# A change to a kernel

A Trainium2 kernel in raw Bass. Each change is traced through the code before it is run; then its result is given, and at the end why.

## The inputs

From the reference program:

~~~python
kernel_name = 'mk_gps_d1_gnn_r8_82fce6'
~~~

The reference program's inputs, by name, type and shape:

~~~text
x: float32 [6250, 256]
src: int32 [106250]
dst: int32 [106250]
edge_attr_16: float32 [106250, 16]
L0_gnn_W1: float32 [256, 256]
L0_gnn_att_src1: float32 [8, 32]
L0_gnn_att_dst1: float32 [8, 32]
L0_gnn_W_e1: float32 [16, 256]
L0_gnn_att_e1: float32 [8, 32]
L0_gnn_b1: float32 [256]
L0_gnn_W2: float32 [256, 256]
L0_gnn_att_src2: float32 [8, 32]
L0_gnn_att_dst2: float32 [8, 32]
L0_gnn_W_e2: float32 [16, 256]
L0_gnn_att_e2: float32 [8, 32]
L0_gnn_b2: float32 [256]
L0_mix_W_qkv: float32 [256, 768]
L0_mix_b_qkv: float32 [768]
L0_mix_W_out: float32 [256, 256]
L0_mix_b_out: float32 [256]
L0_ffn_router_w1: float32 [256, 128]
L0_ffn_router_b1: float32 [128]
L0_ffn_router_w2: float32 [128, 6]
L0_ffn_router_b2: float32 [6]
L0_ffn_expert_w1: float32 [6, 256, 256]
L0_ffn_expert_b1: float32 [6, 256]
L0_ffn_expert_w2: float32 [6, 256, 256]
L0_ffn_expert_b2: float32 [6, 256]
L0_ffn_expert_w3: float32 [6, 256, 256]
L0_ffn_expert_b3: float32 [6, 256]
~~~

## The kernel

This version passes the check below. Parts that the changes do not touch are left out, as marked.

~~~python
from contextlib import ExitStack
import numpy as np
import concourse.bass as bass
from concourse import mybir
F32 = mybir.dt.float32
BF16 = mybir.dt.bfloat16
I32 = mybir.dt.int32
U32 = mybir.dt.uint32
ALU = mybir.AluOpType
ACT = mybir.ActivationFunctionType
AX = mybir.AxisListType
P = 128
N = 6250
E = 106250
F = 256
H = 8
C = F // H
D_EDGE = 16
NEXP = 6
NB = 50
NP = NB * P
GT = P // H
NG = -(-E // (P * GT))
T = NG * GT
EP = T * P
ROW = F + 2 * H
NPC = 3 * H
TW = F + H + NPC // 2
L = 2 * T
NFIX = -(-T // P)
# ... lines 31 to 37 left out
TH = (N - NEXP) // P + NEXP
# ... lines 39 to 49 left out
def build(nc, x, src_t, dst_t, dst_g, first_row, last_row, fix_t, fix_next, edge_b, W1, W2, att, we, cols, Wqkv, bqkv, Wout, rw1, rb1, rw2, rb2, ew1, eb1, ew2, eb2, ew3, eb3, out):
    with ExitStack() as top:
        def sb(name, shape, dt=F32, ctx=top):
            return ctx.enter_context(nc.sbuf_tensor(name, shape, dt))
# ... lines 54 to 57 left out
        table = [nc.dram_tensor(f"table{l}", (NP + l * NFIX * P, TW), F32).ap() for l in range(2)]
        node = nc.dram_tensor("node", (NP + NFIX * P, MW), F32).ap()
        rel_rows = nc.dram_tensor("rel_rows", (T, P), BF16).ap()
        marks = nc.dram_tensor("marks", (NG, GT, H, 2 * WIN), BF16).ap()
        turned_x = nc.dram_tensor("turned_x", (NCH, P, 2, CH), F32).ap()
        squares = nc.dram_tensor("squares", (NP, F), F32).ap()
        base = nc.dram_tensor("base", (NP, F), F32).ap()
        ident = sb("ident", [P, P])
        acc = sb("acc", [P, 2, NP])
# ... lines 67 to 73 stand in the diff
        islast = sb("islast", [P, T])
        first_sb = sb("first_sb", [1, T], I32)
        row_iota = sb("row_iota", [P, P])
        pcolf = sb("pcolf", [P, 1])
        pfar = sb("pfar", [P, 1])
        block_sb = sb("block_sb", [1, T], I32)
        fix_rows = sb("fix_rows", [P, NFIX], I32)
        fix_put = sb("fix_put", [P, NFIX], I32)
        hsel = sb("hsel", [P, 2, P])
        wext = sb("wext", [P, 2, 2, ROW])
        wedge = sb("wedge", [P, 2, H, H])
        gbias = sb("gbias", [P, 2, 2])
        wkq = sb("wkq", [P, 2, 2 * F])
        bkq = sb("bkq", [P, 2 * F])
# ... lines 88 to 94 stand in the diff
        negm = sb("negm", [P, NB])
        colw = sb("colw", [P, NB, 2])
        kx = sb("kx", [P, 2, F])
        ksums = sb("ksums", [P, 6])
        qs = sb("qs", [P, 4, NB])
        first(nc, sb, pb, sem, locals())
        for layer in range(2):
            edges(nc, sb, pb, sem, locals())
            if layer == 0:
                join(nc, sb, pb, sem, locals())
        mid = nc.dram_tensor("mid", (NP, MW), F32).ap()
# ... lines 106 to 111 left out
        who = sb("who", [P, TT], I32)
        owner = sb("owner", [1, TT + 6], I32)
        dispatch(nc, sb, pb, sem, locals())
        experts(nc, sb, pb, sem, locals())
def pieces_of(eng, row, high, rest):
    exact, parts = row[..., F + H:ROW], row[..., F + H:TW].bitcast(BF16)
# ... lines 118 to 120 left out
    eng.drain()
    eng.tensor_copy(parts[..., H:2 * H], rest)
    eng.tensor_copy(parts[..., 0:H], high)
    eng.drain()
# ... lines 125 to 131 stand in the diff
    x, table, turned_x, marks, rel_rows = v["x"], v["table"][0], v["turned_x"], v["marks"], v["rel_rows"]
    NGQ = NG // 4
    with ExitStack() as ctx:
        def tmp(name, shape, dt=F32):
            return sb("t_" + name, shape, dt, ctx)
# ... lines 137 to 142 left out
        row = tmp("row", [P, RR, 2, TW])
# ... lines 144 to 151 left out
        cols = tmp("cols", [P, 8])
# ... lines 153 to 262 left out
        def _(vec):
# ... lines 264 to 290 left out
            def distances():
# ... lines 292 to 301 left out
                nc.vector.scalar_tensor_tensor(fixf[:, 1], fixf[:, 2], float(NP), fixf[:, 1], ALU.add, ALU.mult)
# ... lines 303 to 306 left out
                nc.vector.tensor_tensor(rel[:], dst_sb[:], first_b[:], ALU.subtract).then_inc(s["rel"], 1)
                nc.vector.tensor_tensor(islast[:], dst_sb[:], last_b[:], ALU.is_equal)
            def limits():
                nc.vector.memset(begins[:], 1.0)
                vec.drain()
                nc.vector.tensor_tensor(begins[:, 1:L:2], first_b[:], last_b[:], ALU.not_equal)
                nc.vector.tensor_tensor(begins[:, 2:L:2], first_b[:, 1:T], last_b[:, 0:T - 1], ALU.not_equal)
# ... lines 314 to 320 stand in the diff
                nc.vector.memset(mk[:, :, 1, P:P + 1], 0.0)
                nc.vector.tensor_tensor(mk[:, :, 1, 1:P], dg[:, :, 1:P], dg[:, :, 0:P - 1], ALU.is_equal)
                vec.drain()
# ... lines 324 to 327 left out
            def edge_scores():
                for l, j in ((0, 0), (1, 3)):
                    nc.vector.tensor_tensor(prod[:, 0, :], we[:, l, :], att[:, j, :], ALU.mult)
                    vec.drain()
                    nc.vector.tensor_reduce(we_h[:, l, :], prod[:, 0, :].rearrange("p (h c) -> p h c", c=C), AX.X, ALU.add)
# ... lines 333 to 377 left out
            pieces = {4: distances, 5: limits, 6: limits_of_sums, 7: group_marks, 9: second_scores, 10: edge_scores,
# ... lines 379 to 412 left out
        def _(act):
# ... lines 414 to 426 left out
            def rows(n):
# ... lines 428 to 446 left out
        def _(pe):
# ... lines 448 to 467 left out
            def distances():
                pe.wait_ge(s["rel"], 1)
# ... lines 470 to 481 left out
            def products():
# ... lines 483 to 489 left out
                for a in range(2):
                    for b in range(2):
                        last = nc.tensor.matmul(late[0][:, F + a:F + a + 1], wo[:, b, a * P:a * P + P], cols[:, 6 + b:7 + b],
# ... lines 493 to 503 left out
                    products()
            row_products(NCH - 1)
def edges(nc, sb, pb, sem, v):
# ... lines 507 to 524 stand in the diff
        hot = tmp("hot", [P, RH, 4, P])
        hotT = tmp("hotT", [P, 4, 2, 4, P], BF16)
        relb = tmp("relb", [P, 2, GT, P], BF16)
        mark = tmp("mark", [P, 2, 2, WIN], BF16)
        xT = tmp("xT", [P, 2, 2, P])
        xr = tmp("xr", [P, 2, F])
        if layer == 0:
            xc = tmp("xc", [P, F])
# ... lines 533 to 539 stand in the diff
            kcols = tmp("kcols", [P, NB, 4])
            inv = tmp("inv", [P, 2])
        else:
# ... lines 543 to 559 stand in the diff
        turned_al = ps_al[:, NPC * GT:NPC * GT + P]
# ... lines 561 to 571 stand in the diff
        s_on = sem(f"e{layer}_on", ctx)
        ctx.callback(clear_semaphores, nc, [*s.values(), s_on])
        block = ctx.enter_context(nc.Block())
        @block.sync
        def _(sp):
            def fetch(g, q, i):
                sp.wait_ge(s["scores"], g + 1)
                sp.dma_start(relb[:, q], v["rel_rows"][bass.ds(g * GT, GT), :].unsqueeze(0).broadcast_to((P, GT, P))
                             ).then_inc(s[f"rel{q}"], 16)
                sp.dma_start(eattr[:, q], v["edge_b"][:, bass.ds(g * 2, 2), :]).then_inc(s[f"eattr{q}"], 16)
            def fetch_marks(g, q):
                if not isinstance(g, int) or g >= 2:
                    sp.wait_ge(s["prob"], g - 1)
                sp.dma_start(mark[:, q], marks[bass.ds(g, 1)].rearrange("a k h e -> (a k h) e").rearrange("p (m e) -> p m e", m=2)
# ... lines 586 to 590 left out
            for g in range(4):
                step(g, g % 2, g // 2)
                if g == 0:
                    sp.dma_start(dst_score[:], table[0:NP, F + H:TW].rearrange("(b p) f -> p b f", p=P)).then_inc(s["pieces"], 16)
            for i in range(2, NG // 2):
                for q in range(2):
                    step(2 * i + q, q, i)
            fetch_marks(NG - 1, 1)
# ... lines 599 to 626 stand in the diff
                    else:
                        vec.wait_ge(s["scores"], g + 2)
                for far, number in enumerate((v["pcolf"], v["pfar"])):
                    op = nc.vector.tensor_scalar(hotT[:, r, far], relb[:, q, 4 * r:4 * r + 4, :], number[:, 0:1], None,
                                                 ALU.is_equal)
                op.then_inc(s["hotT"], 1)
            def message(g, q, k):
                if k == 0:
                    vec.wait_ge(s["probT"], g + 1)
                if k % 2 == 0:
# ... lines 637 to 653 stand in the diff
                    vec.drain()
                nc.vector.scalar_tensor_tensor(lr[:], al[:], 0.2, al[:], ALU.mult, ALU.max).then_inc(s["leaky"], 1)
            def highest(g, q, i):
                vec.wait_ge(s[f"mark{q}"], 16 * i + 16)
                vec.wait_ge(s["turned"], g + 1)
                nc.vector.tensor_tensor_scan(peak[:], mark[:, q, 0, 0:P], turned_al, -BIG, ALU.add, ALU.max)
                vec.drain()
            def less_highest(g, q):
                nc.vector.tensor_tensor_scan(seg[:, ::-1], mark[:, q, 0, 1:P + 1][:, ::-1], peak[:, ::-1], -BIG, ALU.add, ALU.max)
                vec.drain()
                nc.vector.tensor_tensor(less[:], turned_al, seg[:], ALU.subtract).then_inc(s["less"], 1)
                nc.vector.tensor_copy(ends[:, bass.ds(g, 1), :, 0:1].rearrange("p a b c -> p (a b c)"), seg[:, 0:P:P - 1])
# ... lines 666 to 670 left out
            def whole(g, q):
                nc.vector.tensor_tensor_scan(tot[:, ::-1], mark[:, q, 0, 1:P + 1][:, ::-1], run[q][:, ::-1], -BIG, ALU.add, ALU.max)
                vec.drain()
                nc.vector.tensor_copy(ends[:, bass.ds(g, 1), :, 1:2].rearrange("p a b c -> p (a b c)"), tot[:, 0:P:P - 1])
                nc.vector.tensor_single_scalar(run[q], tot[:], 1e-16, ALU.add)
# ... lines 676 to 679 left out
            def probability(g, q):
                if not isinstance(g, int) or g > 0:
                    vec.wait_ge(s["probT"], g)
                nc.vector.tensor_tensor(prob[:], ex[q], seg[:], ALU.mult).then_inc(s["prob"], 1)
# ... lines 684 to 690 stand in the diff
                nc.vector.tensor_single_scalar(k2s[:], k2s[:], EPS_DIV, ALU.add)
                vec.drain()
                nc.vector.reciprocal(inv[:, 0:1], k2s[:])
                vec.drain()
                nc.vector.tensor_tensor(inv[:, 1:2], inv[:, 0:1], rstd[:, bass.ds(g, 1)], ALU.mult).then_inc(s["inv"], 1)
            def keys_sums():
                vec.wait_ge(s["cols"], NB + 1)
                nc.vector.tensor_reduce(ksums[:, 0:4], kcols[:].rearrange("p g c -> p c g"), AX.X, ALU.add)
            def mixed(g, q, i):
# ... lines 700 to 705 left out
                nc.vector.scalar_tensor_tensor(base[:, q], ps_b[:, F:2 * F], qs[:, 3, bass.ds(g, 1)], base[:, q],
                                               ALU.mult, ALU.add).then_inc(s["base"], 1)
            def scales():
# ... lines 709 to 719 left out
                nc.vector.tensor_tensor(ksums[:, 0:2], ksums[:, 0:2], inv[:], ALU.mult).then_inc(s["kxs"], 1)
            def key_values():
                vec.wait_ge(s["kv"], 1)
                for a in range(2):
                    op = nc.vector.scalar_tensor_tensor(kvw[:, a, :], bvwk[:], ksums[:, a:a + 1], ps_b[:, a * F:a * F + F],
                                                        ALU.mult, ALU.add)
                op.then_inc(s["kvw"], 1)
            def step(g, q, i, softmax=True, ahead=True):
                n, p = g + 1, 1 - q
                block_too = not isinstance(g, int) or g < NB
                for k in range(GT):
                    message(g, q, k)
                    if layer == 0 and 0 < g <= NB:
                        if k == 5:
                            keys_centred(g - 1)
                        if k == 13:
# ... lines 736 to 774 stand in the diff
            whole(0, 0)
# ... lines 776 to 782 stand in the diff
                step(2 * i, 0, i)
                step(2 * i + 1, 1, i)
            step(NG - 2, 0, NG // 2 - 1, ahead=False)
            step(NG - 1, 1, NG // 2 - 1, softmax=False, ahead=False)
            if layer == 0:
                keys_sums()
        @block.scalar
        def _(act):
            first = [act.alloc_register(f"e{layer}_act{k}") for k in range(GT)]
            def exps(g, q):
                act.wait_ge(s["less"], g + 1)
                nc.scalar.activation(ex[q], less[:], ACT.Exp).then_inc(s["ex"], 1)
            def windows(g, k, at):
                pair = 8 * g + k // 2
                act.wait_ge(s["sum"], pair + 9)
                for e in range(2):
                    act.wait_ge(s["window"], 16 * g + k + e + 1)
                    nc.scalar.activation(acc[:, :, bass.ds(at[k + e], P)], ps_sum[pair % 3][:, e], ACT.Copy).then_inc(s["window"], 1)
# ... lines 801 to 803 left out
            def fetch_block(g, q, i):
                if not isinstance(g, int) or g >= 2:
                    act.wait_ge(s["kq" if layer == 0 else "base"], g - 1 if layer == 0 else g)
                    if layer == 0:
                        act.wait_ge(s["xc"], g)
                act.dma_start(xT[:, q], turned_x[bass.ds(i, 1), :, :, q * P:q * P + P].rearrange("a p b n -> (a p) b n")
                             ).then_inc(s[f"xT{q}"], 16)
                act.dma_start(xr[:, q], x[bass.ds(g * P, P), :]).then_inc(s[f"x{q}"], 16)
                if layer == 1:
                    act.dma_start(q2[:, q], squares[bass.ds(g * P, P), :]).then_inc(s[f"q2{q}"], 16)
            def store_block(g, q):
                if layer == 0:
                    act.wait_ge(s["q2"], g + 1)
                    act.dma_start(squares[bass.ds(g * P, P), :], q2[:, q]).then_inc(s[f"qo{q}"], 16)
                else:
                    act.wait_ge(s["base"], g + 2)
                    act.dma_start(base_rows[bass.ds(g * P, P), :], base[:, q]).then_inc(s[f"bo{q}"], 16)
            def rows_centred(g, q, i):
                act.wait_ge(s[f"x{q}"], 16 * i + 16)
                act.wait_ge(s["kx"], g + 1)
                nc.scalar.activation(xc[:], xr[:, q], ACT.Identity, bias=negm[:, bass.ds(g, 1)]).then_inc(s["xc"], 1)
            def columns(g):
                act.wait_ge(s["kx"], g + 2)
                nc.scalar.activation(kcols[:, bass.ds(g, 1), :].rearrange("p a b -> p (a b)"), ps_a[:, 0:4], ACT.Copy
                                     ).then_inc(s["cols"], 1)
            def block_squares(g, q, i):
                act.wait_ge(s["kqc"], g + 1)
                nc.scalar.activation(k2[:], kq[:, F:2 * F], ACT.Square, accum_out=k2s[:]).then_inc(s["k2"], 1)
                if not isinstance(g, int) or g >= 2:
# ... lines 833 to 839 stand in the diff
                nc.scalar.activation(k4[:], k2[:], ACT.Square, scale=inv[:, 0:1]).then_inc(s["k2r"], 1)
            def squares_turned(g):
                act.wait_ge(s["q2T"], g + 1)
                nc.scalar.activation(q2T[:], ps_a[:, 0:2 * P].rearrange("p (a n) -> p a n", a=2), ACT.Copy).then_inc(s["q2c"], 1)
            def step(g, q, i, softmax=True):
                act.reg_load(first, first_sb[0:1, bass.ds(g * GT, GT)])
                at = [act.snap(first[k], min_val=0, max_val=N) for k in range(GT)]
                block_too = not isinstance(g, int) or g < NB
                for k in range(GT):
                    if k % 2 == 0:
                        windows(g, k, at)
                    if layer == 0:
# ... lines 852 to 861 left out
                    else:
                        if k == 7 and 0 < g <= NB:
                            store_block(g - 1, 1 - q)
                        if k == 11 and block_too:
# ... lines 866 to 881 stand in the diff
                step(2 * i, 0, i)
                step(2 * i + 1, 1, i)
            for g in range(NG - 4, NG - 1):
                step(g, g % 2, g // 2)
            step(NG - 1, 1, NG // 2 - 1, softmax=False)
            if layer == 0:
                act.wait_ge(s["kx"], NB + 1)
                nc.scalar.activation(kx[:], ps_b[:].rearrange("p (a f) -> p a f", a=2), ACT.Copy)
            for q in range(2):
                act.wait_ge(s[("qo" if layer == 0 else "bo") + str(q)], 16 * NB // 2)
        @block.tensor
        def _(pe):
            at_block = [pe.alloc_register(f"e{layer}_pe{k}") for k in range(GT)]
            def scores(g, q, r, i):
                if r == 0:
                    if not isinstance(g, int) or g > 0:
                        pe.wait_ge(s["less"], g)
                    pe.wait_ge(s["pieces"], 16)
                    pe.wait_ge(s[f"eattr{q}"], 16 * i + 16)
                    for a in range(2):
                        nc.tensor.matmul(parts_al[:, H * a:H * a + H, 0:H], eattr[:, q, a, :],
                                         wedge[:, layer], start=(a == 0), stop=False,
                                         skip_group_check=True)
                    pe.reg_load(at_block, v["block_sb"][0:1, bass.ds(g * GT, GT)])
                pe.wait_ge(s["hotT"], 4 * g + r + 1)
                for k in range(4):
                    m = 4 * r + k
                    b = pe.snap(at_block[m], min_val=0, max_val=N // P)
                    for far in range(2):
                        op = nc.tensor.matmul(parts_al[:, m, :], hotT[:, r, far, k, :],
                                              pieces[:, bass.ds(b + far, 1), :].rearrange("p a c -> p (a c)"), start=False,
                                              stop=(r == 3 and k == 3 and far == 1), skip_group_check=True)
                op.then_inc(s["scores" if r == 3 else "part"], 1)
            def turn_alpha(g):
                pe.wait_ge(s["leaky"], g + 1)
                nc.tensor.transpose(turned_al, lr[:], ident[:]).then_inc(s["turned"], 1)
            def turn_prob(g, q):
                pe.wait_ge(s["prob"], g + 1)
# ... lines 920 to 926 stand in the diff
                        op = nc.tensor.matmul(ps_sum[pair % 3][:, e, a], msg[:, (16 * g + k + e) % RM, a * P:a * P + P],
                                              hot[:, (4 * g + k // 4) % RH, (k + e) % 4], start=(e == 0 and a == 0), stop=True,
                                              skip_group_check=True)
                op.then_inc(s["sum"], 1)
            def keys(g, q, i):
                pe.wait_ge(s[f"xT{q}"], 16 * i + 16)
                if g > 0:
                    pe.wait_ge(s["kqc"], g)
                    pe.wait_ge(s["cols"], g)
                for a in range(2):
                    op = nc.tensor.matmul(ps_a[:], xT[:, q, a, :], wkq[:, a, :], start=(a == 0), stop=(a == 1))
                op.then_inc(s["kq"], 1)
            def key_sums(g):
                pe.wait_ge(s["xc"], g + 2)
                pe.wait_ge(s["k2r"], g + 1)
                pe.wait_ge(s["kqc"], min(g + 2, NB))
# ... lines 943 to 950 left out
                op.then_inc(s["kx"], 1)
            def turn_squares(g, q, i):
                pe.wait_ge(s[f"q2{q}"], 16 * i + 16)
# ... lines 954 to 957 left out
            def mix(g, q, i):
# ... lines 959 to 964 left out
                for a in range(2):
                    op = nc.tensor.matmul(ps_b[:, F:2 * F], q2T[:, a, :], kvw[:, a, :], start=(a == 0), stop=(a == 1),
                                          skip_group_check=True)
                op.then_inc(s["mix"], 1)
            def step(g, q, i, softmax=True, ahead=True):
                n, p, m, j = g + 1, 1 - q, g + 2, i + 1
                block_too = not isinstance(g, int) or g < NB
                for k in range(GT):
                    if k % 2 == 1:
                        totals(g, k - 1)
                    if layer == 0:
# ... lines 976 to 978 left out
                            keys(g, q, i)
                    elif block_too:
                        if k == 5:
# ... lines 982 to 993 stand in the diff
            pe.sem_inc(s["sum"], 8)
            pe.sem_inc(s["scores"], 2)
            if layer == 0:
                pe.sem_inc(s["cols"], 1)
                pe.wait_ge(s["xc"], 1)
                for a in range(2):
                    op = nc.tensor.matmul(ps_b[:, a * F:a * F + F], ident[:], xc[:], start=(a == 0), stop=False, skip_group_check=True)
                op.then_inc(s["kx"], 1)
            else:
                pe.sem_inc(s["q2c"], 1)
                pe.sem_inc(s["base"], 1)
                pe.wait_ge(s["kxs"], 1)
                for b in range(2):
                    for a in range(2):
                        op = nc.tensor.transpose(ps_a[:, b * F + a * P:b * F + a * P + P], kxs[:, a, b * P:b * P + P], ident[:])
                op.then_inc(s["kxT"], 1)
            ahead_of_all(0, 4)
            turn_alpha(0)
            if layer == 1:
                pe.wait_ge(s["kxc"], 1)
                for a in range(2):
                    for b in range(2):
                        op = nc.tensor.matmul(ps_b[:, a * F:a * F + F], kxT[:, b, a * P:a * P + P], vw[:, b, :],
                                              start=(b == 0), stop=(b == 1))
# ... lines 1018 to 1023 stand in the diff
            step(1, 1, 0)
            for i in range(1, NG // 2 - 1):
                step(2 * i, 0, i)
                step(2 * i + 1, 1, i)
            step(NG - 2, 0, NG // 2 - 1, ahead=False)
            step(NG - 1, 1, NG // 2 - 1, softmax=False, ahead=False)
# ... lines 1030 to 1041 stand in the diff
        top = tmp("top", [H, L])
        ex, weight = fwd, mx
        inv = tmp("inv", [H, T])
        a = tmp("a", [P, L])
        b = tmp("b", [P, 2, L])
# ... lines 1047 to 1049 left out
        row = tmp("row", [P, RR, 2, TW])
        fix = tmp("fix", [P, NFIX, TW])
# ... lines 1052 to 1074 left out
        def _(pool):
            ksums, qs, cst = v["ksums"], v["qs"], v["cst"]
# ... lines 1077 to 1088 left out
            for f in range(NFIX):
                n = min(P, T - f * P)
                pool.wait_ge(s["fixs"], 1 + (f == NFIX - 1))
                nc.gpsimd.indirect_dma_start(
                    out=result, out_offset=bass.IndirectOffsetOnAxis(ap=fix_put[0:n, f:f + 1], axis=0),
                    in_=fix[0:n, f, :], in_offset=None).then_inc(s["put"], 16)
            pool.wait_ge(s["put"], 16 * NFIX)
        @block.tensor
        def _(pe):
# ... lines 1098 to 1117 left out
            pe.sem_inc(s["row"], 2)
# ... lines 1119 to 1135 left out
            pe.wait_ge(s["inv"], 1)
# ... lines 1137 to 1142 left out
            for f in range(NFIX):
# ... lines 1144 to 1146 left out
                slot, k = divmod(f % 4, 2)
# ... lines 1148 to 1155 left out
        def _(act):
# ... lines 1157 to 1170 left out
            def rows(n, q, i):
# ... lines 1172 to 1181 left out
            act.sem_inc(s["on"], 1)
            act.sem_inc(s["rowc"], 2)
# ... lines 1184 to 1188 left out
            act.wait_ge(s["less"], 1)
# ... lines 1190 to 1192 left out
            rows(NCH - 1, 0, ROUNDS)
# ... lines 1194 to 1197 left out
            for f in range(NFIX):
                n = min(P, T - f * P)
                slot, k = divmod(f % 4, 2)
                act.wait_ge(s["fix"], f + 1)
# ... lines 1202 to 1207 stand in the diff
            nc.vector.tensor_tensor_scan(top[:, ::-1], sep[0:H, 1:L + 1][:, ::-1], fwd[:, ::-1], -BIG, ALU.add, ALU.max)
            vec.drain()
            nc.vector.tensor_tensor(top[:], mx[:], top[:], ALU.subtract).then_inc(s["less"], 1)
# ... lines 1211 to 1214 left out
            nc.vector.tensor_tensor(weight[:, 1:L:2], weight[:, 1:L:2], begins[0:H, 1:L:2], ALU.mult).then_inc(s["weight"], 1)
            vec.wait_ge(s["weight"], 1)
            nc.vector.tensor_tensor_scan(fwd[:], same[0:H, 0:L], weight[:], 0.0, ALU.mult, ALU.add)
            vec.drain()
            nc.vector.tensor_single_scalar(inv[:], fwd[:, 0:L:2], 1e-16, ALU.add)
            vec.drain()
            nc.vector.reciprocal(inv[:], inv[:]).then_inc(s["inv"], 1)
            for half in range(2):
# ... lines 1223 to 1229 left out
                nc.vector.tensor_tensor_scan(b[:, half], same[:, 0:L], a[:], 0.0, ALU.mult, ALU.add)
# ... lines 1231 to 1240 left out
            vec.wait_ge(s["fixc"], NFIX)
            pieces_of(nc.vector, fix[0:n, f], fix_high[0:n, f], fix_rest[0:n, f]).then_inc(s["fixs"], 1)
def last_join(nc, sb, pb, sem, v):
# ... lines 1244 to 1250 stand in the diff
    SHARED = 12
    FIXED = [("fix", j) for j in range(-(-NFIX // 2))]
    ORDER = [("row", c) for c in range(AT)] + FIXED + [("row", c) for c in range(AT, NCH)]
    NS = len(ORDER)
    KEEP = NEXP + 1
# ... lines 1256 to 1261 stand in the diff
        top = tmp("top", [H, L])
        ex, weight, inv = fwd, mx, sm[:, 0:T]
        a = tmp("a", [P, L])
        b = tmp("b", [P, 2, L])
# ... lines 1266 to 1274 left out
        at_i = tmp("at_i", [P, NFIX], I32)
        at = tmp("at", [P, 3, NFIX])
# ... lines 1277 to 1309 left out
        def _(sp):
            def fetch(c):
# ... lines 1312 to 1314 left out
                sp.dma_start(row[:, c % RX, :, F:2 * F], base[c * CH:c * CH + CH, :].rearrange("(b p) f -> p b f", p=P)
                             ).then_inc(s[f"part{c % RX}"], 16)
# ... lines 1317 to 1328 left out
        def _(pool):
            for f in range(NFIX):
                n = min(P, T - f * P)
                nc.gpsimd.indirect_dma_start(
                    out=fix[0:n, f, F:2 * F], out_offset=None, in_=base,
                    in_offset=bass.IndirectOffsetOnAxis(ap=fix_rows[0:n, f:f + 1], axis=0)).then_inc(s["fix_part"], 16)
# ... lines 1335 to 1343 left out
            for m in range(NS):
                kind, c = ORDER[m]
                pool.wait_ge(s["rowc"], m + 1)
                if kind == "row":
                    pool.wait_ge(s[f"part{c % RX}"], 16 * (c // RX) + 16)
                else:
                    pool.wait_ge(s["fix_part"], 16 * NFIX)
                rows = place(m)
                nc.gpsimd.tensor_tensor(rows[:, :, 0:F], rows[:, :, 0:F], rows[:, :, F:2 * F], ALU.add).then_inc(s["sum"], 1)
# ... lines 1353 to 1356 left out
        def _(pe):
# ... lines 1358 to 1366 left out
            def spread(j):
# ... lines 1368 to 1374 left out
                else:
                    pe.wait_ge(s["inv"], 1)
# ... lines 1377 to 1416 left out
            def logit(m):
# ... lines 1418 to 1422 left out
                for k in range(blocks):
                    at = (2 * c + k) * NEXP
# ... lines 1425 to 1455 left out
        def _(act):
# ... lines 1457 to 1475 left out
            def rows(m):
# ... lines 1477 to 1481 left out
                nc.scalar.activation(place(m)[:, :, 0:F], ps_row[0:n, 0:blocks * F].rearrange("p (k f) -> p k f", k=blocks),
                                     ACT.Copy).then_inc(s["rowc"], 1)
# ... lines 1484 to 1502 left out
            for m in range(NS + 4):
# ... lines 1504 to 1507 left out
                if m == 0:
                    act.wait_ge(s["less"], 1)
# ... lines 1510 to 1522 left out
        def _(vec):
            def lanes_of_fixed():
                nc.vector.tensor_single_scalar(at_i[:], fix_put[:], P - 1, ALU.bitwise_and)
                vec.drain()
                nc.vector.tensor_copy(at[:, 0], at_i[:])
                nc.vector.tensor_copy(at[:, 1], fix_put[:])
                vec.drain()
                nc.vector.tensor_tensor(at[:, 2], at[:, 1], at[:, 0], ALU.subtract)
                vec.drain()
                nc.vector.tensor_single_scalar(at[:, 1], at[:, 2], 1.0 / P, ALU.mult)
                nc.vector.memset(of_fix[:], 1.0)
                vec.drain()
                for f in range(NFIX):
# ... lines 1536 to 1541 stand in the diff
                nc.vector.tensor_tensor_scan(top[:, ::-1], sep[0:H, 1:L + 1][:, ::-1], fwd[:, ::-1], -BIG, ALU.add, ALU.max)
                vec.drain()
                nc.vector.tensor_tensor(top[:], mx[:], top[:], ALU.subtract).then_inc(s["less"], 1)
            def weights():
# ... lines 1546 to 1549 left out
                nc.vector.tensor_tensor(weight[:, 1:L:2], weight[:, 1:L:2], begins[0:H, 1:L:2], ALU.mult).then_inc(s["weight"], 1)
            def denominators():
                vec.wait_ge(s["weight"], 1)
                nc.vector.tensor_tensor_scan(top[:], same[0:H, 0:L], weight[:], 0.0, ALU.mult, ALU.add)
                vec.drain()
            def inverses():
                nc.vector.tensor_single_scalar(inv, top[:, 0:L:2], 1e-16, ALU.add)
                vec.drain()
                nc.vector.reciprocal(inv, inv).then_inc(s["inv"], 1)
# ... lines 1559 to 1570 left out
            def whole():
# ... lines 1572 to 1578 left out
                vec.sem_inc(s["total"], 1)
# ... lines 1580 to 1590 left out
            def moments(m):
                n, blocks = lanes(m)
                vec.wait_ge(s["sum"], m + 1)
# ... lines 1594 to 1645 left out
def dispatch(nc, sb, pb, sem, v):
    row_iota, logits, node, fix, fix_put = v["row_iota"], v["logits"], v["node"], v["fix"], v["fix_put"]
    who, owner = v["who"], v["owner"]
    RING = 3
    NQ = -(-NR // 4)
    with ExitStack() as ctx:
        def tmp(name, shape, dt=F32):
            return sb("d_" + name, shape, dt, ctx)
        prob = tmp("prob", [P, NB, NEXP])
# ... lines 1655 to 1692 left out
        s_iota, s_less, s_ex, s_gap, s_e, s_sel, s_ps, s_hot, s_scaled, s_used, s_who, s_weight, s_stored, s_in, s_put = (
            sem("d_" + n, ctx) for n in ("iota", "less", "ex", "gap", "e", "sel", "ps", "hot", "scaled", "used", "who",
# ... lines 1695 to 1699 left out
        def _(sp):
# ... lines 1701 to 1704 left out
            sp.dma_start(node[0:NP].rearrange("(b p) f -> p b f", p=P)[:, :, 2 * F:MW], weight[:]).then_inc(s_stored, 16)
# ... lines 1706 to 1708 left out
        def _(pool):
# ... lines 1710 to 1714 left out
            for f in range(NFIX):
                n = min(P, T - f * P)
                nc.gpsimd.indirect_dma_start(
                    out=node, out_offset=bass.IndirectOffsetOnAxis(ap=fix_put[0:n, f:f + 1], axis=0),
                    in_=fix[0:n, f, :], in_offset=None).then_inc(s_put, 16)
            pool.wait_ge(s_put, 16 * NFIX)
        @block.scalar
        def _(act):
            act.wait_ge(s_less, 1)
            nc.scalar.activation(prob[:], logits[:], ACT.Exp).then_inc(s_ex, 1)
# ... lines 1725 to 1758 left out
        def _(vec):
# ... lines 1760 to 1858 left out
            for c in range(NQ):
                n, q, at = of_chunk(c), c % RING, 4 * c
# ... lines 1861 to 1889 left out
def experts(nc, sb, pb, sem, v):
# ... lines 1891 to 1895 left out
    with ExitStack() as ctx:
        def tmp(name, shape, dt=F32):
            return sb("x_" + name, shape, dt, ctx)
# ... lines 1899 to 1915 left out
        def _(sp):
            sp.wait_ge(s["on"], 1)
            for to, width in ((mid, MW), (out, F)):
                sp.dma_start(to[NP - P:NP, :], z[:, 0, 0:width]).then_inc(s["pad"], 16)
                sp.dma_start(to[N:NP - P, :], z[0:NP - P - N, 0, 0:width]).then_inc(s["pad"], 16)
        @block.gpsimd
        def _(pool):
            nc.gpsimd.memset(z[:, 0, :], 0.0).then_inc(s["on"], 1)
            def fetch(t, of):
# ... lines 1925 to 1927 left out
                nc.gpsimd.indirect_dma_start(
                    out=y[:, u, :], out_offset=None, in_=of,
                    in_offset=bass.IndirectOffsetOnAxis(ap=who[:, t:t + 1], axis=0)).then_inc(s[f"y{u}"], 16)
            def fetch_sums(t):
                nc.gpsimd.indirect_dma_start(
                    out=z[:, t - TH, :], out_offset=None, in_=mid,
                    in_offset=bass.IndirectOffsetOnAxis(ap=who[:, t:t + 1], axis=0)).then_inc(s[f"z{t - TH}"], 16)
            def store(t):
# ... lines 1936 to 1939 left out
                if t < TH:
                    nc.gpsimd.indirect_dma_start(
                        out=mid, out_offset=bass.IndirectOffsetOnAxis(ap=who[:, t:t + 1], axis=0),
                        in_=y[:, u, :], in_offset=None, bounds_check=N - 1, oob_is_err=False).then_inc(s[f"put{u}"], 16)
                else:
                    nc.gpsimd.indirect_dma_start(
                        out=out, out_offset=bass.IndirectOffsetOnAxis(ap=who[:, t:t + 1], axis=0),
                        in_=y[:, u, 0:F], in_offset=None, bounds_check=N - 1, oob_is_err=False).then_inc(s[f"put{u}"], 16)
# ... lines 1948 to 1961 left out
        def _(act):
            regs = [act.alloc_register(f"x_act{k}") for k in range(RY)]
            act.sem_inc(s["ytc"], 2)
            act.sem_inc(s["h1c"], 2)
# ... lines 1966 to 1984 left out
        def _(vec):
            regs = [vec.alloc_register(f"x_vec{k}") for k in range(RY + 3)]
            def weights(k, e):
                nc.vector.tensor_copy(w[:, k % 2].rearrange("p m a f -> p m (a f)"),
                                      ew[:, 0:2, bass.ds(e, 1)].rearrange("p m e a f -> p m (e a f)")).then_inc(s["w"], 1)
# ... lines 1990 to 2022 left out
            vec.sem_inc(s["h2c"], 2)
            vec.sem_inc(s["oc"], 2)
# ... lines 2025 to 2031 left out
        def _(pe):
# ... lines 2033 to 2078 left out
            pe.sem_inc(s["h1"], 2)
            pe.sem_inc(s["h2"], 2)
            pe.sem_inc(s["o"], 1)
# ... lines 2082 to 2111 left out
        for part in ("w1", "b1", "w2", "b2") + (("w3", "b3") if to == "e" else ()):
# ... lines 2113 to 2123 left out
~~~

## The check

Each version is built for the chip and then run in the instruction-level simulator with its race detector on. The run must end, and the outputs must be finite and agree with the reference within bounds. A version can fail by a data race, a semaphore race, a deadlock, NaN or inf, wrong values, a read of memory that it has not written, or a refusal by the build. The simulator fills memory that was never written with NaN and refuses most reads of bytes that still belong to an earlier tile.

## Change 1, to the kernel above

~~~diff
--- before.py
+++ after.py
@@ -67,7 +67,6 @@
         ends = sb("ends", [P, NG, 2, 2])
         begins = sb("begins", [P, L + 1], BF16)
         ends_sep = sb("ends_sep", [P, L + 1], BF16)
-        ends_same = sb("ends_same", [P, L + 1], BF16)
         parts = sb("parts", [P, T, 2, 2])
         src_sb = sb("src_sb", [P, T + GT], I32)
         rel = sb("rel", [P, T])
@@ -88,7 +87,6 @@
         vw = sb("vw", [P, 2, F])
         vwi = sb("vwi", [P, 2, F])
         bvwk = sb("bvwk", [P, F])
-        kvw = sb("kvw", [P, 2, F])
         cst = sb("cst", [P, 4])
         mvs = sb("mvs", [P, NB, 2])
         rstd = sb("rstd", [P, NB])
@@ -125,7 +123,7 @@
     return eng.tensor_tensor(parts[..., 2 * H:NPC], rest, parts[..., H:2 * H], ALU.subtract)
 def first(nc, sb, pb, sem, v):
     ident, wext, wedge, gbias, cst = v["ident"], v["wext"], v["wedge"], v["gbias"], v["cst"]
-    begins, ends_sep, ends_same = v["begins"], v["ends_sep"], v["ends_same"]
+    begins, ends_sep = v["begins"], v["ends_sep"]
     src_sb, rel, islast = v["src_sb"], v["rel"], v["islast"]
     row_iota, hsel, wkq, bkq, vw, vwi = (v[k] for k in ("row_iota", "hsel", "wkq", "bkq", "vw", "vwi"))
     mvs, rstd, negm, colw, bvwk = v["mvs"], v["rstd"], v["negm"], v["colw"], v["bvwk"]
@@ -314,7 +312,6 @@
                 vec.drain()
             def limits_of_sums():
                 nc.vector.tensor_single_scalar(ends_sep[:], begins[:], -BIG, ALU.mult)
-                nc.vector.tensor_scalar(ends_same[:], begins[:], -1.0, 1.0, ALU.mult, ALU.add)
             def group_marks():
                 vec.wait_ge(s["marks_in"], 16)
                 nc.vector.memset(mk[:, :, 1, 0:1], 0.0)
@@ -507,18 +504,19 @@
     layer = v["layer"]
     ident, acc, ends = v["ident"], v["acc"], v["ends"]
     x, marks, turned_x, squares, base_rows = v["x"], v["marks"], v["turned_x"], v["squares"], v["base"]
-    wkq, bkq, vw, vwi, kvw, bvwk = (v[k] for k in ("wkq", "bkq", "vw", "vwi", "kvw", "bvwk"))
+    wkq, bkq, vw, vwi, bvwk = (v[k] for k in ("wkq", "bkq", "vw", "vwi", "bvwk"))
     rstd, negm, colw, kx, ksums, qs = (v[k] for k in ("rstd", "negm", "colw", "kx", "ksums", "qs"))
     parts, src_sb, rel, islast = v["parts"], v["src_sb"], v["rel"], v["islast"]
     first_sb, row_iota, wedge = v["first_sb"], v["row_iota"], v["wedge"]
     table = v["table"][layer]
-    RM = 10
-    RH = 5
+    RM = 12
+    RH = 4
+    RT = 5 * GT // 2
     with ExitStack() as ctx:
         def tmp(name, shape, dt=F32):
             return sb(f"e{layer}_{name}", shape, dt, ctx)
-        idx = tmp("idx", [P, 2, GT], I32)
-        rows = [tmp(f"rows{q}", [P, GT, TW]) for q in range(2)]
+        idx = tmp("idx", [P, 3, GT], I32)
+        rows = tmp("rows", [P, RT, TW])
         dst_score = tmp("dst_score", [P, NB, NPC // 2])
         pieces = dst_score[:].bitcast(BF16)
         eattr = tmp("eattr", [P, 2, 2, P])
@@ -533,7 +531,6 @@
             kq = tmp("kq", [P, 2 * F])
             k2 = tmp("k2", [P, F])
             q2 = tmp("q2", [P, 2, F])
-            q4 = tmp("q4", [P, F])
             k2r = tmp("k2r", [P, F])
             k4 = tmp("k4", [P, F])
             k2s = tmp("k2s", [P, 1])
@@ -543,17 +540,16 @@
             q2 = tmp("q2", [P, 2, F])
             q2T = tmp("q2T", [P, 2, P])
             base = tmp("base", [P, 2, F])
-            kxs = tmp("kxs", [P, 2, F])
-            kxT = tmp("kxT", [P, 2, F])
+            kvw = tmp("kvw", [P, 2, F])
             inv = tmp("inv", [P, 2])
         al = tmp("al", [P, P])
-        lr = tmp("lr", [P, P])
         peak = tmp("peak", [P, P])
         seg = tmp("seg", [P, P])
-        less = tmp("less", [P, P])
-        tot = tmp("tot", [P, P])
-        prob = tmp("prob", [P, P])
+        lr = less = al
+        tot = prob = peak
         msg = tmp("msg", [P, RM, F])
+        if layer == 1:
+            kxs, kxT = msg[:, 0:2, :], msg[:, 2:4, :]
         ps_al = pb(f"e{layer}_ps_al", [P, 512], ctx)
         ps_pr = [pb(f"e{layer}_ps_pr{q}", [P, 512], ctx) for q in range(2)]
         parts_al = ps_al[:, 0:NPC * GT].rearrange("p (k x) -> p k x", k=GT)
@@ -561,11 +557,11 @@
         run, ex, iota = ([ps[:, P * c:P * c + P] for ps in ps_pr] for c in (0, 1, 3))
         ps_sum = [pb(f"e{layer}_ps_sum{q}", [P, 2, 2, P], ctx) for q in range(3)]
         ps_a, ps_b = (pb(f"e{layer}_ps_{n}", [P, 512], ctx) for n in "ab")
-        names = ("idx", "rows0", "rows1", "pieces", "eattr0", "eattr1", "rel0", "rel1", "hotT", "part",
+        names = ("idx", "rows0", "rows1", "rows2", "pieces", "eattr0", "eattr1", "rel0", "rel1", "hotT", "part",
                  "scores", "leaky", "turned", "less", "ex", "prob", "probT", "msg", "sum", "window", "taken",
                  "mark0", "mark1", "x0", "x1", "xT0", "xT1")
         if layer == 0:
-            names += ("kq", "kqc", "xc", "k2", "q2", "inv", "k2r", "kx", "cols", "qo0", "qo1")
+            names += ("kq", "kqc", "xc", "k2", "q2", "q4", "inv", "k2r", "kx", "cols", "qo0", "qo1")
         else:
             names += ("q20", "q21", "q2T", "q2c", "mix", "base", "bo0", "bo1", "kxs", "kxT", "kxc", "kv", "kvw")
         s = {n: sem(f"e{layer}_{n}", ctx) for n in names}
@@ -599,28 +595,28 @@
         @block.gpsimd
         def _(pool):
             pool.sem_inc(s_on, 1)
-            def gather(g, q):
+            def gather(g):
                 pool.wait_ge(s["idx"], g + 1)
                 for k in range(GT):
                     pool.wait_ge(s["msg"], 16 * g + k + 1)
                     nc.gpsimd.indirect_dma_start(
-                        out=rows[q][:, k, :], out_offset=None, in_=table[0:NP],
-                        in_offset=bass.IndirectOffsetOnAxis(ap=idx[:, q, k:k + 1], axis=0)).then_inc(s[f"rows{q}"], 16)
-            for i in range(0, NG // 2):
-                for q in range(2):
-                    gather(2 * i + q, q)
+                        out=rows[:, (16 * g + k) % RT, :], out_offset=None, in_=table[0:NP],
+                        in_offset=bass.IndirectOffsetOnAxis(ap=idx[:, g % 3, k:k + 1], axis=0)).then_inc(s[f"rows{g % 3}"], 16)
+            for g in range(NG):
+                gather(g)
         @block.vector
         def _(vec):
             def one_hots(g, r, c):
                 slot = (4 * g + r) % RH
                 if 4 * g + r >= RH:
-                    vec.wait_ge(s["sum"], 8 * g + 2 * r)
+                    vec.wait_ge(s["sum"], 8 * g + 2 * r + 10 - 2 * RH)
                 nc.vector.tensor_copy(hot[:, slot, :, P - 1:P], islast[:, bass.ds(g * GT + 4 * r, 4)].unsqueeze(2))
                 nc.vector.tensor_tensor(hot[:, slot, :, 0:P - 1], iota[c][:, 0:P - 1].unsqueeze(1).broadcast_to((P, 4, P - 1)),
                                         rel[:, bass.ds(g * GT + 4 * r, 4)].unsqueeze(2).broadcast_to((P, 4, P - 1)), ALU.is_equal)
-            def turned_hots(g, q, r, i):
+            def turned_hots(g, r):
+                q = g % 2
                 if r == 0:
-                    vec.wait_ge(s[f"rel{q}"], 16 * i + 16)
+                    vec.wait_ge(s[f"rel{q}"], 16 * (g // 2) + 16)
                 if g > 0:
                     if r < 3:
                         vec.wait_ge(s["part"], 3 * g - 2 + r)
@@ -637,17 +633,20 @@
                     vec.wait_ge(s["sum"], 8 * g + k // 2 + 9 - RM // 2)
                 nc.vector.tensor_tensor(
                     msg[:, (16 * g + k) % RM, :].rearrange("p (h c) -> p h c", c=C),
-                    rows[q][:, k, 0:F].rearrange("p (h c) -> p h c", c=C),
+                    rows[:, (16 * g + k) % RT, 0:F].rearrange("p (h c) -> p h c", c=C),
                     ps_pr[q][:, H * k:H * k + H].unsqueeze(2).broadcast_to((P, H, C)), ALU.mult).then_inc(s["msg"], 1)
-            def indices(g, q):
-                nc.vector.tensor_copy(idx[:, q, :], src_sb[:, bass.ds(g * GT, GT)]).then_inc(s["idx"], 1)
-            def leaky(g, q, i, more=True):
-                vec.wait_ge(s[f"rows{q}"], 256 * i + 256)
-                if more:
-                    indices(g + 2, q)
+            def indices(g):
+                nc.vector.tensor_copy(idx[:, g % 3, :], src_sb[:, bass.ds(g * GT, GT)]).then_inc(s["idx"], 1)
+            def leaky(g):
+                vec.wait_ge(s[f"rows{g % 3}"], 256 * (g // 3) + 256)
+                if g + 3 < NG:
+                    indices(g + 3)
                 vec.wait_ge(s["scores"], g + 3)
                 by_tile = al[:].rearrange("p (k h) -> p k h", h=H)
-                nc.vector.tensor_tensor(by_tile, parts_al[:, :, 0:H], rows[q][:, :, F:F + H], ALU.add)
+                at = 16 * g % RT
+                for k0, k1 in ((0, GT),) if at + GT <= RT else ((0, RT - at), (RT - at, GT)):
+                    slot = (at + k0) % RT
+                    nc.vector.tensor_tensor(by_tile[:, k0:k1], parts_al[:, k0:k1, 0:H], rows[:, slot:slot + k1 - k0, F:F + H], ALU.add)
                 vec.drain()
                 for j in range(1, 3):
                     nc.vector.tensor_tensor(by_tile, parts_al[:, :, j * H:j * H + H], by_tile, ALU.add)
@@ -684,7 +683,7 @@
             def keys_centred(g):
                 vec.wait_ge(s["kq"], g + 1)
                 if g > 0:
-                    vec.wait_ge(s["q2"], g)
+                    vec.wait_ge(s["q4"], g)
                 nc.vector.tensor_tensor(kq[:], ps_a[:], bkq[:], ALU.add).then_inc(s["kqc"], 1)
             def keys_scales(g):
                 vec.wait_ge(s["k2"], g + 1)
@@ -736,39 +735,39 @@
                             keys_scales(g - 1)
                     if layer == 1 and k == 5 and 0 < g <= NB:
                         mixed(g - 1, p, (g - 1) // 2)
-                    if k in (1, 5, 9):
-                        one_hots(g, {1: 1, 5: 2, 9: 3}[k], q)
+                    if k in (1, 4, 8):
+                        one_hots(g, {1: 1, 4: 2, 8: 3}[k], q)
                     if softmax and k == 13:
                         one_hots(n, 0, q)
-                    if ahead and k in (2, 3, 6, 14):
-                        turned_hots(g + 2, q, {2: 0, 3: 1, 6: 2, 14: 3}[k], i + 1)
-                    if softmax and k == 4:
-                        leaky(n, p, i if p == 1 else i + 1, more=ahead)
-                    if softmax and k == 8:
+                    if k in (10, 11, 14, 15) and g + 3 < NG:
+                        turned_hots(g + 3, {10: 0, 11: 1, 14: 2, 15: 3}[k])
+                    if k == 12 and ahead:
+                        leaky(g + 2)
+                    if softmax and k == 2:
                         highest(n, p, i if p == 1 else i + 1)
                         less_highest(n, p)
-                    if softmax and k == 10:
+                    if softmax and k == 5:
                         running(n, p)
-                    if softmax and k == 11:
+                    if softmax and k == 6:
                         whole(n, p)
-                    if softmax and k == 12:
+                    if softmax and k == 7:
                         inverse(p)
                         probability(n, p)
-            vec.sem_inc(s["msg"], 32)
+            vec.sem_inc(s["msg"], RT)
             vec.wait_ge(s_on, 1)
             for c in range(2):
                 nc.vector.tensor_copy(iota[c], row_iota[:])
             vec.drain()
-            indices(0, 0)
-            indices(1, 1)
+            for g in range(3):
+                indices(g)
             if layer == 0:
                 nc.vector.memset(xc[:], 0.0).then_inc(s["xc"], 1)
             else:
                 scales()
             one_hots(0, 0, 1)
             for r in range(4):
-                turned_hots(0, 0, r, 0)
-            leaky(0, 0, 0)
+                turned_hots(0, r)
+            leaky(0)
             highest(0, 0, 0)
             less_highest(0, 0)
             running(0, 0)
@@ -776,7 +775,10 @@
             inverse(0)
             probability(0, 0)
             for r in range(4):
-                turned_hots(1, 1, r, 0)
+                turned_hots(1, r)
+            leaky(1)
+            for r in range(4):
+                turned_hots(2, r)
             if layer == 1:
                 key_values()
             for i in range(0, NG // 2 - 1):
@@ -833,7 +835,7 @@
                     act.wait_ge(s[f"qo{q}"], 16 * i)
                 nc.scalar.activation(q2[:, q], kq[:, 0:F], ACT.Square, accum_out=qs[:, 0, bass.ds(g, 1)]).then_inc(s["q2"], 1)
                 act.wait_ge(s["q2"], g + 1)
-                nc.scalar.activation(q4[:], q2[:, q], ACT.Square, accum_out=qs[:, 1, bass.ds(g, 1)])
+                nc.scalar.activation(kq[:, 0:F], q2[:, q], ACT.Square, accum_out=qs[:, 1, bass.ds(g, 1)]).then_inc(s["q4"], 1)
             def keys_scaled(g):
                 act.wait_ge(s["inv"], g + 1)
                 nc.scalar.activation(k2r[:], k2[:], ACT.Copy, scale=inv[:, 1:2])
@@ -866,16 +868,17 @@
                             squares_turned(g)
                     if k == (12 if layer == 0 else 8) and g + 1 < NB:
                         fetch_block(g + 1, 1 - q, i + q)
-                    if softmax and k == 3:
-                        exps(g + 1, 1 - q)
+                    if k == 13 and g + 2 < NG:
+                        exps(g + 2, q)
             act.sem_inc(s["window"], 1)
             act.sem_inc(s["taken"], 3)
             act.sem_inc(s["ex"], 1)
             fetch_block(0, 0, 0)
             if layer == 1:
                 act.wait_ge(s["kxT"], 1)
-                nc.scalar.activation(kxT[:], ps_a[:].rearrange("p (b c) -> p b c", b=2), ACT.Copy).then_inc(s["kxc"], 1)
+                nc.scalar.activation(kxT, ps_a[:].rearrange("p (b c) -> p b c", b=2), ACT.Copy).then_inc(s["kxc"], 1)
             exps(0, 0)
+            exps(1, 1)
             step(0, 0, 0)
             step(1, 1, 0)
             for i in range(1, NG // 2 - 2):
@@ -920,7 +923,7 @@
                 nc.tensor.transpose(ps_pr[q][:, 0:P], prob[:], ident[:]).then_inc(s["probT"], 1)
             def totals(g, k):
                 pair = 8 * g + k // 2
-                pe.wait_ge(s["msg"], 16 * g + 32 + k + 2)
+                pe.wait_ge(s["msg"], 16 * g + RT + k + 2)
                 pe.wait_ge(s["taken"], pair + 1)
                 for e in range(2):
                     for a in range(2):
@@ -982,12 +985,12 @@
                             turn_squares(g, q, i)
                         if k == 15:
                             mix(g, q, i)
-                    if softmax and k == 4:
-                        turn_alpha(n)
-                    if softmax and k == 12:
+                    if ahead and k in (3, 4, 5, 6):
+                        scores(m, q, k - 3, j)
+                    if ahead and k == 12:
+                        turn_alpha(m)
+                    if softmax and k == 8:
                         turn_prob(n, p)
-                    if ahead and k in (9, 10, 11, 14):
-                        scores(m, q, {9: 0, 10: 1, 11: 2, 14: 3}[k], j)
             def ahead_of_all(g, rounds):
                 for r in range(rounds):
                     scores(g, g, r, 0)
@@ -1018,6 +1021,7 @@
                 op.then_inc(s["kv"], 1)
             turn_prob(0, 0)
             ahead_of_all(1, 4)
+            turn_alpha(1)
             if layer == 1:
                 pe.wait_ge(s["kvw"], 1)
             step(0, 0, 0)
@@ -1030,12 +1034,13 @@
 def join(nc, sb, pb, sem, v):
     acc, ends, parts = v["acc"], v["ends"], v["parts"]
     ident, hsel, wext, gbias, fix_put = v["ident"], v["hsel"], v["wext"], v["gbias"], v["fix_put"]
-    begins, sep, same = v["begins"], v["ends_sep"], v["ends_same"]
+    begins, sep = v["begins"], v["ends_sep"]
     result = v["table"][1]
     Q = L // 4
     with ExitStack() as ctx:
         def tmp(name, shape, dt=F32):
             return sb(f"j_{name}", shape, dt, ctx)
+        same = tmp("same", [P, L], BF16)
         mx = tmp("mx", [H, L])
         sm = tmp("sm", [H, L])
         fwd = tmp("fwd", [H, L])
@@ -1202,6 +1207,8 @@
                 nc.scalar.activation(fix[0:n, f, 0:ROW], ps_row[slot][k][0:n, 0:ROW], ACT.Copy).then_inc(s["fixc"], 1)
         @block.vector
         def _(vec):
+            nc.vector.tensor_scalar(same[:], begins[:, 0:L], -1.0, 1.0, ALU.mult, ALU.add)
+            vec.drain()
             vec.wait_ge(s["picked"], 4)
             nc.vector.tensor_tensor_scan(fwd[:], sep[0:H, 0:L], mx[:], -BIG, ALU.add, ALU.max)
             vec.drain()
@@ -1244,7 +1251,7 @@
     acc, ends, parts, fix, node, base = v["acc"], v["ends"], v["parts"], v["fix"], v["node"], v["base"]
     ident, hsel, gbias, row_iota, cst, logits = v["ident"], v["hsel"], v["gbias"], v["row_iota"], v["cst"], v["logits"]
     fix_rows, fix_put = v["fix_rows"], v["fix_put"]
-    begins, sep, same = v["begins"], v["ends_sep"], v["ends_same"]
+    begins, sep = v["begins"], v["ends_sep"]
     RX = 6
     Q = L // 4
     AT = 16
@@ -1256,6 +1263,7 @@
     with ExitStack() as ctx:
         def tmp(name, shape, dt=F32):
             return sb(f"l_{name}", shape, dt, ctx)
+        same = tmp("same", [P, L], BF16)
         mx = tmp("mx", [H, L])
         sm = tmp("sm", [H, L])
         fwd = tmp("fwd", [H, L])
@@ -1536,6 +1544,7 @@
                     nc.vector.tensor_scalar(in_lane[:, f, :], row_iota[:], at[:, 0, f:f + 1], None, ALU.is_equal)
                     nc.vector.tensor_scalar(in_block[:, f, :], row_iota[:, 0:NB], at[:, 1, f:f + 1], None, ALU.is_equal)
             def peaks():
+                nc.vector.tensor_scalar(same[:], begins[:, 0:L], -1.0, 1.0, ALU.mult, ALU.add)
                 vec.wait_ge(s["picked"], 4)
                 nc.vector.tensor_tensor_scan(fwd[:], sep[0:H, 0:L], mx[:], -BIG, ALU.add, ALU.max)
                 vec.drain()
~~~

### Trace

1. Hunks in order.
 - `ends_same` and the top-level `kvw` go. `first` no longer fills `ends_same`.
 - `edges`: `RM` 10→12, `RH` 5→4, new `RT = 40`, `idx` gets 3 slots, `rows` becomes one ring of 40 tiles.
 - `q4` buffer goes. `kvw` becomes a layer 1 temporary. `lr = less = al`, `tot = prob = peak`. `kxs`/`kxT` lie in `msg` slots 0–3.
 - New semaphores `rows2` and `q4`. New gather indices and changed `one_hots` and `totals` waits.
 - `leaky`, `turned_hots`, `turn_alpha`, `scores` and `exps` move by part of a group.
 - `join`/`last_join`: `same` is a temporary of width L.

2. Sizes: GT=16, NG=52, T=832, L=1664, RT=40, NB=50. The python loops give integer g; the middle loop ends at g=49, then 50 and 51.

3. Gather ring. Tile n waits `msg` >= n+1, and `msg` starts at 40, so message n-40 is complete. Tiles 0–39 start at once; tile 47 needs 48, which is message 7. `leaky(2)` stands at step 0, k=12, after 13 messages, so no cycle. Last group: tile 831 needs message 791 (g=49, k=7), and `leaky(51)` comes at g=49, k=12. The score columns of a slot are read by `leaky`, earlier on VectorE than its message.

4. `rows` semaphores. Group g counts 256*(g//3)+256 on `rows{g%3}`: g=0 256, g=3 512, g=51 4608. Group g+3 needs `indices(g+3)`, issued after the wait for group g, so one group at a time uses a semaphore and the idx slot is free. The split: `at` is 0,16,32,8,24; at 32 the pieces are (0,8) on slots 32–39 and (8,16) on slots 0–7. Correct.

5. `msg` and `hot`. Message n reuses slot n-12, whose pair is n/2-6; `sum` starts at 8, so the needed value is n/2+3, equal to `8*g + k//2 + 9 - 6`. Quad h reuses h-4, last pair 2h-7, needed value 2h+2, equal to `8g+2r+10-8`. Quad (g+1,0) at k=13 needs pair 8g+1, done at PE k=3. Quads 1,2,3 at k=1,4,8 precede messages 4,8,12. `totals` waits 16g+40+k+2, which is messages k and k+1.

6. Turned one-hots. `turned_hots(g+3)` runs at k=10,11,14,15; r<3 waits `part` >= 3(g+3)-2+r, which is `scores(g+2,r)`, at PE k=3..5; r=3 waits for the whole, PE k=6. `relb` of G waits `16*(G//2)+16`; its fetch waits `scores` >= G+1, so group G-2 is through. G=3: rel1 >= 32, fetch waits for scores(1), done in the prologue. The last, G=51, comes at g=48; PE uses it at g=49.

7. Does `al` survive its three roles? `leaky(g+2)` writes it at k=12. `turn_alpha(g+2)` reads it at PE k=12; `less(g+2)` overwrites it only after `highest` waited `turned`. ACT reads it in `exps(g+2)`; the next `leaky(g+3)` comes after `running(g+2)`, whose body is left out but whose scan needs ex, and the `ex` semaphore exists for that. The in-place max is elementwise.

8. Does `peak` survive? `prob(g)` is read by PE `turn_prob(g)`; `highest(g+1)` writes peak at step g, k=2, after `message` at k=0 waited `probT` >= g+1. Within a group peak is consumed by `less_highest` before `whole` writes tot, and tot is read into `ends` and `run[q]` before `probability`. The drains in `inverse` are left out.

9. PSUM bank `ps_al`. `scores(g+2)` waits `less` >= g+2, given at step g, k=2; after that VectorE leaves the bank until `leaky(g+2)` waits for the scores. `turn_alpha` follows `leaky`. No two engines meet.

10. Bank `ps_pr[q]`: ACT now issues `exps(g+2, q)` in step g while VectorE reads messages g from that bank. Is this a collision? It waits `less` >= g+3, given at vector step g+1, k=2. From there VectorE reads bank 1-q (messages g+1, `one_hots(g+1,2,...)`) until `running` at k=5. No overlap. `turn_prob(n,p)` at k=8 writes p while VectorE reads q.

11. Does that ACT wait make a cycle? ACT at k=13 has emptied windows through pair 8g+6, so `taken` is 8g+10 and PE may run pair 8g+9. Vector step g+1, k=2 needs: probT(g+1) from PE k=8, `sum` up to 8g+12 (pair 8g+3), and turned(g+2) from PE k=12. None needs windows(g,14). PE's `totals(g+1,4)` needs it, after the `less` in question. `keys_scales` at k=13 needs ACT `block_squares`; its slot is in left-out lines, and any k up to 13 precedes `exps`. In layer 1 the printed k=7, 8, 11 tasks precede it.

12. Prologue. VectorE: leaky(0), softmax(0), turned_hots(1), leaky(1), turned_hots(2), key_values. PE: scores(0), turn_alpha(0), kv, turn_prob(0), scores(1) after less(0), turn_alpha(1), wait kvw. ACT: kxT, exps(0), exps(1), the latter waiting for vector step 0, k=2, which needs no later ACT work. turned_hots(2) waits part 4..6 and scores 4, given by scores(1). No cycle.

13. `kxs`, `kxT` in `msg`: message(0,0) follows `key_values`, which waits `kv`; PE's kv products come after its transposes of kxs and after reading kxT. All readers are finished.

14. q4: ACT writes kq[:,0:F] after waiting for its own `q2`; `keys_centred(g)` now waits `q4` >= g. ACT's FIFO puts the kq[:,F:2F] read earlier. `key_sums` operands are left out; its printed waits name xc and k2r, not kq contents.

15. `same`: VectorE writes it, drains, then scans read [:,0:L]. In `last_join` the write precedes drains in `peaks`, and `denominators` comes later. `begins` was filled in an earlier block.

16. Space in layer 0: +8832 rows, +64 idx, msg and hot cancel, −3330 ends_same, −2048 kvw, −1024 q4, −2048 aliases: about +450 bytes. Layer 1 shrinks. The total cannot be formed.

17. The riskiest new access is ACT's write of `ex[q]`, closed by `act.wait_ge(s["less"], g + 1)`. Remaining doubt lies in the unseen ACT slots and 450 bytes of layer 0. The forecast is a pass.

Verdict before the run: it passes the check (chance of passing: 80 in 100).

### Result

The version passed the check. It also gave the right result on a Trainium2 chip.

## Why change 1 passed

A near version failed with a data race:

~~~text
RaceCondition: Single-core race (core 0)
WRITE(e0_hot) without proper synchronization with prior op READ(e0_hot) which is PE instruction #4111, but this WRITE is only synchronized with PE instructions through #4109.
Prior Instruction I-37304 :  PE Matmult out=[dt.float32@e0_ps_sum0_set+128:[[512, 128], [1, 128]]] in=[dt.float32@e0_hot_set+1280:[[2048, 128], [1, 128]], dt.float32@e0_msg_set+1664:[[3072, 128], [1, 128]]] start_tensor_calc=False stop_tensor_calc=True tile_size=(128, 128) tile_position=(0, 0) 
Current Instruction I-9801 : DVE TensorCopy wait:S[e0_sum]>=412 out=[dt.float32@e0_hot_set+1151:[[2048, 128], [128, 4]]] in=[dt.float32@islast_set+824:[[832, 128], [1, 4]]] 
~~~

From that version to this one:

~~~diff
--- before.py
+++ after.py
@@ -610,5 +610,5 @@
                 slot = (4 * g + r) % RH
                 if 4 * g + r >= RH:
-                    vec.wait_ge(s["sum"], 8 * g + 2 * r)
+                    vec.wait_ge(s["sum"], 8 * g + 2 * r + 10 - 2 * RH)
                 nc.vector.tensor_copy(hot[:, slot, :, P - 1:P], islast[:, bass.ds(g * GT + 4 * r, 4)].unsqueeze(2))
                 nc.vector.tensor_tensor(hot[:, slot, :, 0:P - 1], iota[c][:, 0:P - 1].unsqueeze(1).broadcast_to((P, 4, P - 1)),
~~~

The change cuts the one-hot ring with `RH = 4`, so quad h = 4g + r overwrites quad h−4, which PE may still read. That quad's last pair is 2(h−4)+1 = 2h−7. `pe.sem_inc(s["sum"], 8)` gives an offset of 8, so the pair is finished at `sum` = 2h+2. The new `8 * g + 2 * r + 10 - 2 * RH` is exactly 2h+2. The old `8 * g + 2 * r` is 2h, which was exact for `RH = 5`, where the last pair is 2h−9.

The near version kept 2h. Its message fits g=51, r=2: `islast_set+824` is 51·16+8, `hot_set+1151` is 2·512+127 (slot 2), and the wait is 408+4 = 412. The reader at `hot_set+1280` is slot 2, entry 2: tile 810 of g=50, whose message slot is 810 mod 12 = 6, matching `msg_set+1664` (6·256+128). Tile 810 belongs to pair 405, finished only at 414. The passing wait gives 414. The wait of 412 by itself covers only pair 403. `message` at k=4 has already waited for 413, which is pair 404. That fits the message's #4109, because the reader #4111 is the second matmul of pair 405, two matmuls later. The rule, that a write needs proper synchronization with a prior read of those bytes by another engine, comes from the message; the counts come from the code.

The other rings and aliases close by similar counts. The run on the chip also gave the right result.

The trace in hindsight. The forecast was right. Step 5 decided it: "last pair 2h-7, needed value 2h+2" recounts correctly and is the margin the near version lacked.

Step 14 is false where it says of `key_sums` "its printed waits name xc and k2r, not kq contents": the printed waits also include `pe.wait_ge(s["kqc"], min(g + 2, NB))`.

Step 17 put the greatest risk in `ex[q]`; the evidence points to `hot`.

Steps 7, 8 and 11 rested partly on left-out lines: the body of `running`, the drains in `inverse`, and the ACT slots and `taken` increments. The pass settles these doubts for the tested run, and settles that layer 0 fits after the growth of about 450 bytes in step 16, recounted as 446.

To carry over. When a ring shared by two engines changes its slot count, recompute each reuse wait from the last reader of the overwritten slot, including the semaphore's starting offset. A constant that was exact for five slots is two increments short for four.
